# Graph network forward pass: message layers, attention and convolutions over edges

A Trainium2 kernel in raw Bass, and a series of changes to it. Each change is traced through the code, then its result is given.

The kernel runs five message layers in a `Fori` plus a last call, then attention and graph-convolution passes over 65536 edges in 64 octets of eight 128-edge tiles. In `edge_pass` the Pool engine gathers node rows into the 16-slot `ring`, the vector engine builds one-hot matrices in `S`, the tensor engine multiplies them with `ring` into `psA`, and the vector engine adds each result to a block of `AGG`. `node_phase` is a software pipeline over 32 node blocks: transposes, matmuls, a vector step and, where `store` is given, a DMA from the two-slot buffer `tab` to a table in DRAM. Counting semaphores that never reset order the engines inside a Block, several of them seeded at setup so that a first use finds its buffer free. Between Blocks the Block end orders the engines.

## The inputs

The reference program's inputs, by name, type and shape:

~~~text
x: float32 [4096, 256]
src: int32 [65536]
dst: int32 [65536]
edge_attr_16: float32 [65536, 16]
edge_weight: float32 [65536]
L0_gnn_vn_emb0: float32 [256]
L0_gnn_We: float32 [5, 16, 256]
L0_gnn_be: float32 [5, 256]
L0_gnn_W1: float32 [5, 256, 512]
L0_gnn_b1: float32 [5, 512]
L0_gnn_W2: float32 [5, 512, 256]
L0_gnn_b2: float32 [5, 256]
L0_gnn_bn_g: float32 [5, 256]
L0_gnn_bn_b: float32 [5, 256]
L0_gnn_bn_m: float32 [5, 256]
L0_gnn_bn_v: float32 [5, 256]
L0_gnn_Wv1: float32 [4, 256, 256]
L0_gnn_bv1: float32 [4, 256]
L0_gnn_vn_g: float32 [4, 256]
L0_gnn_vn_b: float32 [4, 256]
L0_gnn_vn_m: float32 [4, 256]
L0_gnn_vn_v: float32 [4, 256]
L0_gnn_Wv2: float32 [4, 256, 256]
L0_gnn_bv2: float32 [4, 256]
L1_gnn_W_rel: float32 [256, 256]
L1_gnn_b_rel: float32 [256]
L1_gnn_W_root: float32 [256, 256]
L1_gnn_gamma: float32 [256]
L1_gnn_beta: float32 [256]
L2_gnn_W: float32 [256, 256]
L2_gnn_att_src: float32 [8, 32]
L2_gnn_att_dst: float32 [8, 32]
L2_gnn_bias: float32 [256]
L3_gnn_W1: float32 [256, 256]
L3_gnn_b1: float32 [256]
L3_gnn_W2: float32 [256, 256]
L3_gnn_b2: float32 [256]
L3_gnn_W3: float32 [256, 256]
L3_gnn_b3: float32 [256]
~~~

## The kernel

This version passes the check below. Parts that the changes do not touch are left out, as marked.

~~~python
import numpy as np
import concourse.bass as bass
from concourse import mybir
from contextlib import ExitStack
F32 = mybir.dt.float32
I32 = mybir.dt.int32
ALU = mybir.AluOpType
ACT = mybir.ActivationFunctionType
AX = mybir.AxisListType
P = 128
N = 4096
D = 256
E = 65536
FE = 16
L = 5
DH = 2 * D
HEADS = 8
C = D // HEADS
NB = N // P
NT = E // P
U = 8
NO = NT // U
NG = NO // 2
RING = 2 * U
GW = D + HEADS
AW = D + HEADS + 1
RW = AW + 3
EPS = 1e-5
BIG = 1e38
PLAIN, MESSAGE, WEIGHTED, ATTEND = range(4)
DVE, PE = mybir.EngineType.DVE, mybir.EngineType.PE
def build(nc, x, src, dst, edge_attr, edge_weight, vn_emb0, We, be, W1, b1, W2, b2, bn_g, bn_b, bn_m, bn_v,
# ... lines 33 to 35 left out
    with ctx:
        def sb(name, shape, dt=F32):
            return ctx.enter_context(nc.sbuf_tensor(name, shape, dt))
        def pb(name, shape):
            return ctx.enter_context(nc.psum_tensor(name, shape, F32))
        def sem(name):
            return ctx.enter_context(nc.semaphore(name))
        node_table = nc.dram_tensor("node_table", [N, D], F32, kind="Internal").ap()
        att_table = nc.dram_tensor("att_table", [N, GW], F32, kind="Internal").ap()
        score_table = nc.dram_tensor("score_table", [N, HEADS], F32, kind="Internal").ap()
        target_table = nc.dram_tensor("target_table", [N, 2 * HEADS], F32, kind="Internal").ap()
        range_scratch = nc.dram_tensor("range_scratch", [NO, 2], I32, kind="Internal").ap()
        H = sb("H", [P, NB * D])
        AGG = sb("AGG", [P, NB * AW])
        EAT = sb("EAT", [P, NO * P])
        Y = EAT
# ... lines 52 to 54 left out
        S = sb("S", [P, U, P])
# ... lines 56 to 114 left out
        onehot_used = sem("onehot_used")
        unit_added = sem("unit_added")
        enc_staged = sem("enc_staged")
        encoded = sem("encoded")
        pre_added = sem("pre_added")
        message = sem("message")
        logits = sem("logits")
        exps = sem("exps")
        weighed = sem("weighed")
        d16_ready = sem("d16_ready")
        scoresT = sem("scoresT")
        runs_ready = sem("runs_ready")
        runsT = sem("runsT")
        picks_ready = sem("picks_ready")
        t_in = sem("t_in")
        t_done = sem("t_done")
        t_copied = sem("t_copied")
        hid_done = sem("hid_done")
        hid_relu = sem("hid_relu")
        o_done = sem("o_done")
        o_used = sem("o_used")
        tab_ready = sem("tab_ready")
        stored = [sem("stored0"), sem("stored1")]
        stored_s = [sem("stored_s0"), sem("stored_s1")]
        par = sem("par")
        sq = sem("sq")
        sqp = sem("sqp")
        loads_seen = sem("loads_seen")
        nd = nc.vector.alloc_register("units_dve")
        npe = nc.tensor.alloc_register("units_pe")
        def flat(ap):
            return ap.rearrange("p a b -> p (a b)")
        def copied(o, i):
            return nc.vector.tensor_scalar(o, i, 1.0, None, ALU.mult)
        def row_bcast(ap):
            return ap.partition_broadcast(P)
        def span_of(eng, h):
            lo = eng.value_load(span_row[0:1, bass.ds(2 * h, 1)], min_val=0, max_val=NB - 1)
            cnt = eng.value_load(span_row[0:1, bass.ds(2 * h + 1, 1)], min_val=1, max_val=NB)
            return lo, cnt
        def edge_pass(kind, k, l=0, loads=None):
            width = AW if kind == ATTEND else D
            gw = GW if kind == ATTEND else D
            table = att_table if kind == ATTEND else node_table
            with nc.Block() as block:
                @block.sync
                def _(sp):
                    if loads:
                        loads(sp)
                @block.gpsimd
                def _(pool):
                    with pool.Fori(0, NG) as i:
                        for half in range(2):
                            r = slice(U * half, U * half + U)
                            cols = bass.ds(RING * i + U * half, U)
                            pool.wait_ge(octet_free, NO * k + 2 * i + 1 + half)
                            nc.gpsimd.tensor_copy(idx[:, r], src_i[:, cols])
                            if kind == ATTEND:
                                nc.gpsimd.tensor_copy(idx_d[:, r], dst_i[:, cols])
                            pool.drain()
                            for q in range(U * half, U * half + U):
                                nc.gpsimd.indirect_dma_start(
                                    ring[:, q, 0:gw], None, table,
                                    bass.IndirectOffsetOnAxis(ap=idx[:, q:q + 1], axis=0)).then_inc(gathered[q], 16)
                                if kind == ATTEND:
                                    nc.gpsimd.indirect_dma_start(
                                        gt[:, q, :], None, target_table,
                                        bass.IndirectOffsetOnAxis(ap=idx_d[:, q:q + 1], axis=0)
                                    ).then_inc(gathered_d[q], 16)
                @block.tensor
                def _(pe):
                    with pe.Fori(0, NG) as i:
                        for half in range(2):
                            o = NO * l + 2 * i + half
                            if kind == MESSAGE:
                                pe.wait_ge(enc_staged, o + 1)
                                pe.wait_ge(pre_added, U * o)
                                for g in range(U // 2):
                                    nc.tensor.matmul(psE[:, 512 * g:512 * g + 512], el[:, half, :],
                                                     WeBig[:, 512 * g:512 * g + 512],
                                                     start=True, stop=True).then_inc(encoded, 1)
                            _, cnt = span_of(pe, 2 * i + half)
                            with pe.Fori(0, cnt) as _j:
                                c = pe.snap(npe)
                                pe.wait_ge(unit_added, c)
                                for u in range(U):
                                    q = U * half + u
                                    if kind == MESSAGE:
                                        pe.wait_ge(message, U * o + u + 1)
                                    elif kind == ATTEND:
                                        pe.wait_ge(weighed, U * (2 * i + half) + u + 1)
                                    else:
                                        pe.wait_ge(gathered[q], 16 * (NG * k + i + 1))
                                    pe.wait_ge(onehot_ready, c + u + 1)
                                    mm = nc.tensor.matmul(psA[:, 0:width], S[:, u, :], ring[:, q, 0:width],
                                                          start=(u == 0), stop=(u == U - 1))
                                    mm.then_inc(onehot_used, 1)
                                pe.reg_add(npe, npe, U)
                            pe.drain().then_inc(octet_free, 1)
                @block.scalar
                def _(act):
                    if kind == MESSAGE:
                        with act.Fori(0, NG) as i:
                            for half in range(2):
                                o = NO * l + 2 * i + half
                                act.wait_ge(encoded, U + 4 * (o - 1))
                                nc.scalar.copy(el[:, half, :], EAT[:, bass.ds((2 * i + half) * P, P)]
                                               ).then_inc(enc_staged, 1)
                                for u in range(U):
                                    q = U * half + u
                                    act.wait_ge(pre_added, U * o + u + 1)
                                    nc.scalar.activation(ring[:, q, 0:D], ring[:, q, 0:D], ACT.Relu
                                                         ).then_inc(message, 1)
                    if kind == ATTEND:
                        with act.Fori(0, NG) as i:
                            for half in range(2):
                                act.wait_ge(logits, 2 * i + half + 1)
                                nc.scalar.activation(ring[:, U * half:U * half + U, D:GW], al[:, :, :], ACT.Exp
                                                     ).then_inc(exps, 1)
                @block.vector
                def _(dve):
                    nc.vector.memset(AGG[:, :], 0.0)
                    dve.drain()
                    with dve.Fori(0, NG) as i:
                        for half in range(2):
                            h = 2 * i + half
                            o = NO * l + h
                            if kind == MESSAGE:
                                for u in range(U):
                                    q = U * half + u
                                    dve.wait_ge(gathered[q], 16 * (NG * k + i + 1))
                                    dve.wait_ge(encoded, 4 * o + u // 2 + 1 + U)
                                    nc.vector.tensor_tensor(ring[:, q, 0:D], ring[:, q, 0:D],
                                                            psE[:, D * u:D * u + D], ALU.add).then_inc(pre_added, 1)
                            if kind == ATTEND:
                                for u in range(U):
                                    q = U * half + u
                                    dve.wait_ge(gathered[q], 16 * (NG * k + i + 1))
                                    dve.wait_ge(gathered_d[q], 16 * (i + 1))
                                r = slice(U * half, U * half + U)
                                nc.vector.tensor_tensor(al[:, :, :], ring[:, r, D:GW], gt[:, r, 0:HEADS], ALU.add)
                                dve.drain()
                                nc.vector.scalar_tensor_tensor(al[:, :, :], al[:, :, :], 0.2, al[:, :, :],
                                                               ALU.mult, ALU.max)
                                dve.drain()
                                nc.vector.tensor_tensor(al[:, :, :], al[:, :, :], gt[:, r, HEADS:2 * HEADS],
                                                        ALU.subtract).then_inc(logits, 1)
                                dve.wait_ge(exps, h + 1)
                                for u in range(U):
                                    q = U * half + u
                                    hv = ring[:, q, 0:D].rearrange("p (h c) -> p h c", h=HEADS)
                                    nc.vector.tensor_tensor(
                                        hv, hv, ring[:, q, D:GW].unsqueeze(2).to_broadcast([P, HEADS, C]),
                                        ALU.mult).then_inc(weighed, 1)
                            lo, cnt = span_of(dve, h)
                            with dve.Fori(0, cnt) as j:
                                c = dve.snap(nd)
                                blk = nc.s_assert_within(lo + j, 0, NB - 1,
                                                         skip_runtime_bounds_check_because="lo + cnt <= NB")
                                for u in range(U):
                                    dve.wait_ge(onehot_used, c + u + 1)
                                    t = U * h + u
                                    nc.vector.tensor_scalar(
                                        S[:, u, :], iota[:, bass.ds(blk * P, P)], dst_f[:, bass.ds(t, 1)],
                                        weight[:, bass.ds(t, 1)] if kind == WEIGHTED else None,
                                        ALU.is_equal, ALU.mult if kind == WEIGHTED else ALU.bypass
                                    ).then_inc(onehot_ready, 1)
                                dve.wait_ge(onehot_used, c + 2 * U)
                                dve.wait_ge(unit_added, c)
                                a = AGG[:, bass.ds(blk * AW, width)]
                                nc.vector.tensor_tensor(a, a, psA[:, 0:width], ALU.add).then_inc(unit_added, U)
                                dve.reg_add(nd, nd, U)
        def max_pass(k):
            with nc.Block() as block:
                @block.gpsimd
                def _(pool):
                    with pool.Fori(0, NG) as i:
                        pool.wait_ge(scoresT, i)
                        nc.gpsimd.tensor_copy(idx[:, :], src_i[:, bass.ds(RING * i, RING)])
                        pool.drain()
                        for q in range(RING):
                            nc.gpsimd.indirect_dma_start(
                                gs[:, HEADS * q:HEADS * q + HEADS], None, score_table,
                                bass.IndirectOffsetOnAxis(ap=idx[:, q:q + 1], axis=0)).then_inc(gathered[q], 16)
                @block.tensor
                def _(pe):
                    with pe.Fori(0, NG) as i:
                        for q in range(RING):
                            pe.wait_ge(gathered[q], 16 * (NG * k + i + 1))
                        pe.wait_ge(d16_ready, i + 1)
                        nc.tensor.transpose(psE[:, 0:P], gs[:, :], ident[:, :])
                        nc.tensor.transpose(psE[:, 512:512 + P], d16[:, :], ident[:, :]).then_inc(scoresT, 1)
                        pe.wait_ge(runs_ready, i + 1)
                        nc.tensor.transpose(psE[:, 1024:1024 + P], run[:, :], ident[:, :])
                        nc.tensor.transpose(psE[:, 1536:1536 + P], last[:, :], ident[:, :]).then_inc(runsT, 1)
                        pe.wait_ge(picks_ready, i + 1)
                        for half in range(2):
                            _, cnt = span_of(pe, 2 * i + half)
                            with pe.Fori(0, cnt) as _j:
                                c = pe.snap(npe)
                                pe.wait_ge(unit_added, c)
                                for u in range(U):
                                    pe.wait_ge(onehot_ready, c + u + 1)
                                    nc.tensor.matmul(psA[:, (HEADS + 1) * u:(HEADS + 1) * (u + 1)], S[:, u, :],
                                                     picks[:, U * half + u, :], start=True, stop=True
                                                     ).then_inc(onehot_used, 1)
                                pe.reg_add(npe, npe, U)
                            pe.drain().then_inc(octet_free, 1)
                @block.vector
                def _(dve):
                    nc.vector.memset(DTp[:, 0:P], -1.0)
                    nc.vector.memset(DTp[:, 2 * P:3 * P], -2.0)
                    nc.vector.memset(GTp[:, 0:P], 0.0)
                    nc.vector.tensor_copy(a_max[:, :, :], a_src[:, :, :])
                    dve.drain()
                    uns = dve.value_load(unsorted_i[0:1, 0:1], min_val=0, max_val=1)
                    am = flat(a_max[:, :, :])
                    GT, DT = GTp[:, P:2 * P], DTp[:, P:2 * P]
                    with dve.Fori(0, NG) as i:
                        dve.wait_ge(scoresT, i)
                        copied(d16[:, :].rearrange("p (q h) -> p q h", h=HEADS),
                               dst_f[:, bass.ds(RING * i, RING)].unsqueeze(2).to_broadcast([P, RING, HEADS])
                               ).then_inc(d16_ready, 1)
                        dve.wait_ge(scoresT, i + 1)
                        nc.vector.tensor_copy(GT, psE[:, 0:P])
                        nc.vector.tensor_copy(DT, psE[:, 512:512 + P])
                        dve.drain()
                        with dve.If(uns > 0):
                            nc.vector.tensor_copy(run[:, :], GT)
                            nc.vector.memset(last[:, :], 1.0)
                            dve.drain()
                            with dve.Fori(1, P) as s:
                                nc.vector.tensor_tensor(pen[:, :], DT, DTp[:, bass.ds(P - s, P)], ALU.is_equal)
                                dve.drain()
                                nc.vector.tensor_scalar(pen[:, :], pen[:, :], 1.0, BIG, ALU.subtract, ALU.mult)
                                dve.drain()
                                nc.vector.tensor_tensor(pen[:, :], pen[:, :], GTp[:, bass.ds(P - s, P)], ALU.add)
                                dve.drain()
                                nc.vector.tensor_tensor(run[:, :], run[:, :], pen[:, :], ALU.max)
                                dve.drain()
                                nc.vector.tensor_tensor(pen[:, :], DT, DTp[:, bass.ds(s + P, P)], ALU.not_equal)
                                dve.drain()
                                nc.vector.tensor_tensor(last[:, :], last[:, :], pen[:, :], ALU.mult)
# ... lines 358 to 373 left out
                        for half in range(2):
                            h = 2 * i + half
                            lo, cnt = span_of(dve, h)
                            with dve.Fori(0, cnt) as j:
# ... lines 378 to 396 left out
                                nc.vector.tensor_tensor(a, a, cmax[:, :], ALU.max)
                                dve.drain().then_inc(unit_added, U)
                                dve.reg_add(nd, nd, U)
        def staged(eng, *stages):
            for b in range(2):
                for s, stage in enumerate(stages):
                    if b >= s:
                        stage(b - s, (b - s) % 2, (b - s) // 2)
            with eng.Fori(1, NB // 2) as j:
                for q in range(2):
                    for s, stage in enumerate(stages):
                        stage(2 * j + (q - s), (q - s) % 2, j + (q - s) // 2)
            for b in range(NB, NB + 2):
                for s, stage in enumerate(stages):
                    if b - s < NB:
                        stage(b - s, (b - s) % 2, (b - s) // 2)
        turned = (psT, psV)
        def result_of(q):
            return psE[:, 512 * (2 + q):512 * (2 + q) + D]
        def node_phase(m, pre, post, hidden=False, second=False, bias=False, store=None, st=0, pool_post=None,
                       loads=None):
            def ready(b):
                return NB * m + b + 3
            def free(b):
                return NB * m + b + 1
            def rest(b, q, hb):
                pass
            with nc.Block() as block:
                @block.sync
                def _(sp):
                    if loads:
                        loads(sp)
                    def put(b, q, hb):
                        sp.wait_ge(tab_ready, NB * st + b + 1)
                        store(sp, b, q).then_inc(stored[q], 16)
                    if store:
                        staged(sp, put)
                        for q in range(2):
                            sp.wait_ge(stored[q], 16 * (NB // 2) * (st + 1))
                        sp.sem_inc(loads_seen, 1)
                @block.gpsimd
                def _(pool):
                    def add(b, q, hb):
                        pool.wait_ge(o_used, ready(b))
                        pool.wait_ge(stored[q], 16 * ((NB // 2) * st + hb))
                        pool_post(pool, b, q).then_inc(tab_ready, 1)
                    if pool_post:
                        staged(pool, add)
                @block.vector
                def _(dve):
                    def before(b, q, hb):
                        dve.wait_ge(t_done, free(b))
                        pre(dve, b, q).then_inc(t_in, 1)
                    def after(b, q, hb):
                        dve.wait_ge(o_done, ready(b))
                        if store and not pool_post:
                            dve.wait_ge(stored[q], 16 * ((NB // 2) * st + hb))
                        post(dve, b, q).then_inc(o_used, 1)
                        if store and not pool_post:
                            dve.drain().then_inc(tab_ready, 1)
                    if hidden:
                        staged(dve, before, rest, after)
                    else:
                        staged(dve, before, after)
                @block.tensor
                def _(pe):
                    def turn(b, q, hb):
                        pe.wait_ge(t_in, ready(b))
                        pe.wait_ge(t_copied, free(b))
                        for f in range(2):
                            ins = nc.tensor.transpose(turned[q][:, P * f:P * f + P],
                                                      tin[:, q, P * f:P * f + P], ident[:, :])
                        if second:
                            for f in range(2):
                                ins = nc.tensor.transpose(turned[q][:, D + P * f:D + P * f + P],
                                                          tin2[:, q, P * f:P * f + P], ident[:, :])
                        ins.then_inc(t_done, 1)
                    def hid(b, q, hb):
                        pe.wait_ge(t_copied, ready(b))
                        pe.wait_ge(hid_relu, free(b))
                        for j in range(4):
                            for f in range(2):
                                ins = nc.tensor.matmul(psE[:, 512 * q + P * j:512 * q + P * j + P],
                                                       w1_sb[:, f, P * j:P * j + P], tT[:, q, P * f:P * f + P],
                                                       start=(f == 0), stop=(f == 1))
                        ins.then_inc(hid_done, 1)
                    def result(b, q, hb):
                        pe.wait_ge(hid_relu if hidden else t_copied, ready(b))
                        pe.wait_ge(o_used, free(b))
                        terms = ([(hT[:, q, P * j:P * j + P], w2_sb[:, j, :]) for j in range(4)] if hidden else
                                 [(tT[:, q, P * f:P * f + P], wa_sb[:, f, :]) for f in range(2)])
                        if second:
                            terms += [(tT2[:, q, P * f:P * f + P], wb_sb[:, f, :]) for f in range(2)]
                        if bias:
                            terms.append((ones[0:1, :], bias_row[0:1, :]))
                        for n, (a, w) in enumerate(terms):
                            ins = nc.tensor.matmul(result_of(q), a, w,
                                                   start=(n == 0), stop=(n == len(terms) - 1))
                        ins.then_inc(o_done, 1)
                    if hidden:
                        staged(pe, turn, hid, result)
                    else:
                        staged(pe, turn, result)
                        pe.sem_inc(hid_done, NB)
                @block.scalar
                def _(act):
                    def copy(b, q, hb):
                        act.wait_ge(t_done, ready(b))
                        act.wait_ge(hid_done if hidden else o_done, free(b))
                        ins = nc.scalar.copy(tT[:, q, :], turned[q][:, 0:D])
                        if second:
                            ins = nc.scalar.copy(tT2[:, q, :], turned[q][:, D:2 * D])
                        ins.then_inc(t_copied, 1)
                    def relu(b, q, hb):
                        act.wait_ge(hid_done, ready(b))
                        act.wait_ge(o_done, free(b))
                        for j in range(4):
                            ins = nc.scalar.activation(hT[:, q, P * j:P * j + P],
                                                       psE[:, 512 * q + P * j:512 * q + P * j + P],
                                                       ACT.Relu, bias=b1_col[:, j:j + 1])
                        ins.then_inc(hid_relu, 1)
                    if hidden:
                        staged(act, copy, relu)
                    else:
                        staged(act, copy)
        def on_vector(steps):
            with nc.Block() as block:
                @block.vector
                def _(dve):
                    for step in steps:
                        step()
                        dve.drain()
        def on_scalar(steps):
            with nc.Block() as block:
                @block.scalar
                def _(act):
                    for step in steps:
                        step()
                        act.drain()
        def on_tensor(steps):
            with nc.Block() as block:
                @block.tensor
                def _(pe):
                    for step in steps:
                        step()
        def blk(t, b, w=D, pitch=D):
            return t[:, bass.ds(b * pitch, w)] if not isinstance(b, int) else t[:, b * pitch:b * pitch + w]
        def whole(t, w=D, pitch=D):
            return t[:, 0:NB * pitch].rearrange("p (b f) -> p b f", f=pitch)[:, :, 0:w]
        def over(row, nb=NB):
            return row.unsqueeze(1).to_broadcast([P, nb, D])
# ... lines 548 to 550 left out
                def _(sp):
                    copy_in(sp, block_copied, block_count, *copies)
# ... lines 553 to 558 left out
            sp.wait_ge(s, count[0])
        node_view = node_table.rearrange("(b p) f -> p b f", p=P)
        dma_block((src_i[:, :].rearrange("p (h u) -> p h u", u=U), src.rearrange("(h p u) -> p h u", p=P, u=U)),
                  (dst_i[:, :].rearrange("p (h u) -> p h u", u=U), dst.rearrange("(h p u) -> p h u", p=P, u=U)),
                  (weight[:, :].rearrange("p (h u) -> p h u", u=U),
                   edge_weight.rearrange("(h p u) -> p h u", p=P, u=U)),
                  (whole(H), x.rearrange("(b p) f -> p b f", p=P)),
                  (vn[:, :], row_bcast(vn_emb0)))
        iota_t = AGG[:, 0:N].bitcast(I32)
        with nc.Block() as block:
            @block.gpsimd
            def _(pool):
                nc.gpsimd.iota(iota_t, pattern=[[1, N]], base=0, channel_multiplier=0)
                nc.gpsimd.iota(iota_i[:, :], pattern=[[1, P]], base=0, channel_multiplier=-1)
            @block.tensor
            def _(pe):
                pe.reg_mov(npe, 0)
                pe.sem_inc(octet_free, 2)
                pe.sem_inc(onehot_used, U)
                pe.sem_inc(encoded, 8)
                for s in (t_in, t_done, t_copied, hid_done, hid_relu, o_done, o_used):
                    pe.sem_inc(s, 2)
            @block.vector
            def _(dve):
                dve.reg_mov(nd, 0)
                nc.vector.memset(ones[:, :], 1.0)
                nc.vector.memset(eps[:, :], EPS)
                nc.vector.memset(WeBig[:, :], 0.0)
                nc.vector.memset(ring[:, :, AW - 1:AW], 1.0)
                nc.vector.tensor_copy(dst_f[:, :], dst_i[:, :])
        blk_t = AGG[:, N:N + NT].bitcast(I32)
        on_vector([
            lambda: nc.vector.tensor_copy(iota[:, :], iota_t),
            lambda: nc.vector.tensor_scalar(ident[:, :], iota_i[:, :], 0.0, None, ALU.is_equal),
            lambda: nc.vector.tensor_scalar(blk_t, dst_i[:, :], P.bit_length() - 1, None, ALU.arith_shift_right),
            lambda: nc.vector.tensor_reduce(small[:, 0:NO], blk_t.rearrange("p (h u) -> p h u", u=U), AX.X, ALU.min),
            lambda: nc.vector.tensor_reduce(small[:, NO:2 * NO], blk_t.rearrange("p (h u) -> p h u", u=U),
                                            AX.X, ALU.max),
        ])
# ... lines 598 to 629 left out
            def _(pe):
                for g in range(NO // 4):
                    if g >= 4:
                        pe.wait_ge(eat_c, g - 3)
                    for c in range(4):
                        ins = nc.tensor.transpose(psE[:, 512 * (g % 4) + P * c:512 * (g % 4) + P * c + P],
                                                  AGG[:, (4 * g + c) * P:(4 * g + c + 1) * P], ident[:, :])
                    ins.then_inc(eat_t, 1)
            @block.vector
            def _(dve):
                for g in range(NO // 4):
                    dve.wait_ge(eat_t, g + 1)
                    nc.vector.tensor_copy(EAT[:, 512 * g:512 * g + 512], psE[:, 512 * (g % 4):512 * (g % 4) + 512]
                                          ).then_inc(eat_c, 1)
        def load_we(sp, s, value, l):
            for u in range(U):
                sp.dma_start(WeBig[FE * u:FE * u + FE, D * u:D * u + D], at(We, l)).then_inc(s, 16)
            sp.dma_start(be_row[:, :], row_bcast(at(be, l))).then_inc(s, 16)
            sp.wait_ge(s, value)
            sp.sem_inc(loads_seen, 1)
        def at(t, l):
            return t[bass.ds(l, 1)].squeeze(0) if not isinstance(l, int) else t[l]
        we_loaded = sem("we_loaded")
        with nc.Block() as block:
            @block.sync
            def _(sp):
                load_we(sp, we_loaded, 16 * (U + 1), 0)
        on_vector([
            lambda: nc.vector.tensor_tensor(whole(H), whole(H), over(vn[:, :]), ALU.add),
            lambda: nc.vector.tensor_tensor(whole(AGG), whole(H), over(be_row[:, :]), ALU.add),
        ])
        dma_block((node_view, whole(AGG)))
        layer_loaded = sem("layer_loaded")
        v_pe, v_dve, v_act = sem("v_pe"), sem("v_dve"), sem("v_act")
        ROWS = 8
        def layer(l, last_layer):
            def loads(sp):
                n = 0
                for o, i in ([(w1_sb[:, :, :], at(W1, l).rearrange("(f p) n -> p f n", p=P)),
                              (w2_sb[:, :, :], at(W2, l).rearrange("(f p) n -> p f n", p=P)),
                              (rows[:, 0, :], row_bcast(at(bn_v, l))), (rows[:, 1, :], row_bcast(at(bn_g, l))),
                              (rows[:, 2, :], row_bcast(at(bn_m, l))), (rows[:, 3, :], row_bcast(at(bn_b, l))),
                              (rows[:, 4, :], row_bcast(at(b2, l)))] +
                             [(b1_col[:, j:j + 1], at(b1, l)[P * j:P * j + P].unsqueeze(1)) for j in range(4)]):
                    sp.dma_start(o, i).then_inc(layer_loaded, 16)
                    n += 1
                sp.wait_ge(layer_loaded, 16 * n * (l + 1))
                sp.sem_inc(loads_seen, 1)
            edge_pass(MESSAGE, l, l, loads)
            if not last_layer:
                with nc.Block() as block:
                    @block.sync
                    def _(sp):
                        virtual_loads(sp, l)
                    @block.tensor
                    def _(pe):
                        for b in range(NB):
                            ins = nc.tensor.matmul(psV[:, 0:D], ones[:, :], H[:, D * b:D * b + D],
                                                   start=(b == 0), stop=(b == NB - 1))
            on_scalar([lambda: nc.scalar.activation(rows[:, 0, :], rows[:, 0, :], ACT.Sqrt, bias=eps[:, 0:1])] +
                      ([] if last_layer else
                       [lambda: nc.scalar.activation(vrows[:, 0, :], vrows[:, 0, :], ACT.Sqrt, bias=eps[:, 0:1])]))
            on_vector([
                lambda: nc.vector.reciprocal(rows[:, 0, :], rows[:, 0, :]),
                lambda: nc.vector.tensor_tensor(scale_row[:, :], rows[:, 0, :], rows[:, 1, :], ALU.mult),
                lambda: nc.vector.tensor_tensor(bias_row[:, :], rows[:, 4, :], rows[:, 2, :], ALU.subtract),
                lambda: nc.vector.tensor_tensor(bias_row[:, :], bias_row[:, :], scale_row[:, :], ALU.mult),
# ... lines 697 to 727 left out
            def pre(dve, b, q):
                return nc.vector.tensor_tensor(tin[:, q, :], blk(H, b), blk(AGG, b, D, agg_pitch), ALU.add)
            def post(dve, b, q):
                h = blk(H, b)
                if last_layer:
                    return nc.vector.tensor_tensor(blk(AGG, b, D, agg_pitch), result_of(q), h, ALU.add)
                nc.vector.scalar_tensor_tensor(h, result_of(q), 0.0, h, ALU.max, ALU.add)
                dve.drain()
                return nc.vector.tensor_tensor(h, h, vn[:, :], ALU.add)
            def table_rows(pool, b, q):
                return nc.gpsimd.tensor_tensor(tab[:, q, 0:D], blk(H, b), be_row[:, :], ALU.add)
            def store(sp, b, q):
                return sp.dma_start(node_rows(b), tab[:, q, 0:D])
            if last_layer:
                node_phase(l, pre, post, hidden=True, bias=True)
            else:
                with nc.Block() as block:
                    @block.sync
                    def _(sp):
                        load_we(sp, we_loaded, 16 * (U + 1) * (l + 2), l + 1)
                node_phase(l, pre, post, hidden=True, bias=True, store=store, st=l, pool_post=table_rows)
        agg_pitch = AW
        def node_rows(b):
            return node_table[bass.ds(b * P, P), :] if not isinstance(b, int) else node_table[b * P:b * P + P, :]
        vrows = sb("vrows", [P, 6, D])
        tin2 = sb("tin2", [P, 2, D])
        virtual_loaded = sem("virtual_loaded")
        def virtual_loads(sp, l):
            n = 0
            for o, i in [(wa_sb[:, :, :], at(Wv1, l).rearrange("(f p) n -> p f n", p=P)),
                         (wb_sb[:, :, :], at(Wv2, l).rearrange("(f p) n -> p f n", p=P)),
                         (vrows[:, 0, :], row_bcast(at(vn_v, l))), (vrows[:, 1, :], row_bcast(at(vn_g, l))),
                         (vrows[:, 2, :], row_bcast(at(vn_m, l))), (vrows[:, 3, :], row_bcast(at(vn_b, l))),
                         (vrows[:, 4, :], row_bcast(at(bv1, l))), (vrows[:, 5, :], row_bcast(at(bv2, l)))]:
                sp.dma_start(o, i).then_inc(virtual_loaded, 16)
                n += 1
            sp.wait_ge(virtual_loaded, 16 * n * (l + 1))
            sp.sem_inc(loads_seen, 1)
        with nc.Fori(0, L - 1) as l:
            layer(l, False)
        layer(L - 1, True)
        def layer_norm():
            with nc.Block() as block:
                @block.vector
                def _(dve):
                    with dve.Fori(0, NB // 2) as j:
                        for q in range(2):
                            b = 2 * j + q
                            nc.vector.bn_stats(flat(stats[:, :, :])[:, bass.ds(b * 6, 6)],
                                               AGG[:, bass.ds(b * AW, D)])
                    dve.drain()
                    for b in range(NB):
                        nc.vector.bn_aggr(mv[:, b, :], stats[:, b, :])
            on_scalar([lambda: nc.scalar.activation(rstd[:, :], mv[:, :, 1:2].rearrange("p b o -> p (b o)"),
                                                    ACT.Sqrt, bias=eps[:, 0:1])])
            with nc.Block() as block:
                @block.vector
                def _(dve):
                    nc.vector.reciprocal(rstd[:, :], rstd[:, :])
                    dve.drain()
                    with dve.Fori(0, NB // 2) as j:
                        for q in range(2):
                            b = 2 * j + q
                            nc.vector.tensor_scalar(H[:, bass.ds(b * D, D)], AGG[:, bass.ds(b * AW, D)],
                                                    flat(mv[:, :, :])[:, bass.ds(b * 2, 1)],
                                                    rstd[:, bass.ds(b, 1)], ALU.subtract, ALU.mult)
# ... lines 794 to 798 left out
        def col_w(w):
            return w.rearrange("(f p) n -> p f n", p=P)
        def second_loads(sp):
            copy_in(sp, block_copied, block_count, (w1_sb[:, :, 0:D], col_w(W_rel)), (w1_sb[:, :, D:2 * D], col_w(W_root)),
                    (bias_row[:, :], row_bcast(b_rel)), (rows[:, 0, :], row_bcast(gamma)),
                    (rows[:, 1, :], row_bcast(beta)))
# ... lines 805 to 812 left out
        def pre_second(dve, b, q):
            copied(tin2[:, q, :], blk(H, b))
            dve.drain()
            return copied(tin[:, q, :], blk(AGG, b, D, AW))
        def to_agg(dve, b, q):
            return copied(blk(AGG, b, D, AW), result_of(q))
# ... lines 819 to 842 left out
        def pre_h(dve, b, q):
            return copied(tin[:, q, :], blk(H, b))
# ... lines 845 to 858 left out
        def store_att(sp, b, q):
            t = att_table[bass.ds(b * P, P), :] if not isinstance(b, int) else att_table[b * P:b * P + P, :]
            return sp.dma_start(t, tab[:, q, :])
        node_phase(L + 1, pre_h, post_att, store=store_att, st=L - 1)
        dma_block((score_table.rearrange("(b p) h -> p b h", p=P), a_src[:, :, :]))
        max_pass(L + 1)
# ... lines 865 to 897 left out
        def dv(b):
            return dinv[:, bass.ds(b, 1)] if not isinstance(b, int) else dinv[:, b:b + 1]
# ... lines 900 to 905 left out
        def post_conv(dve, b, q):
            nc.vector.tensor_scalar(tab[:, q, 0:D], result_of(q), dv(b), None, ALU.mult)
            return nc.vector.tensor_scalar(blk(Y, b), result_of(q), dv(b), None, ALU.mult)
        def store_conv(sp, b, q):
            return sp.dma_start(node_rows(b), tab[:, q, 0:D])
        for n, (w, bb) in enumerate(((gW1, gb1), (gW2, gb2), (gW3, gb3))):
            dma_block((wa_sb[:, :, :], col_w(w)))
            node_phase(L + 2 + n, pre_conv if n else pre_h, post_conv, store=store_conv, st=L + n)
            dma_block((rows[:, 0, :], row_bcast(bb)))
            edge_pass(PLAIN, L + 3 + n)
# ... lines 916 to 923 left out
_INS = ["x", "src", "dst", "edge_attr_16", "edge_weight", "L0_gnn_vn_emb0", "L0_gnn_We", "L0_gnn_be", "L0_gnn_W1",
# ... lines 925 to 929 left out
def kernel(**inputs):
# ... lines 931 to 934 left out
    for name in _INS:
        a = np.ascontiguousarray(inputs[name])
        arrays[f"in_{name}"] = a
        args.append(nc.dram_tensor(f"in_{name}", a.shape, mybir.dt.from_np(a.dtype), kind="ExternalInput").ap())
    args.append(nc.dram_tensor("out_dram", [N, D], F32, kind="ExternalOutput").ap())
# ... lines 940 to 943 left out
~~~

## The check

Each version is built for the chip and then run in the instruction-level simulator with its race detector on. The run must end, and the outputs must be finite and agree with the reference within bounds. A version can fail by a data race (a PSUM bank conflict among them), a semaphore race, a deadlock, NaN or inf, wrong values, a read of memory that it has not written, or a refusal by the build. The simulator fills memory that was never written with NaN and refuses most reads of bytes that still belong to an earlier tile.

## Change 1, to the kernel above

~~~diff
--- before.py
+++ after.py
@@ -135,7 +135,6 @@
         o_used = sem("o_used")
         tab_ready = sem("tab_ready")
         stored = [sem("stored0"), sem("stored1")]
-        stored_s = [sem("stored_s0"), sem("stored_s1")]
         par = sem("par")
         sq = sem("sq")
         sqp = sem("sqp")
@@ -188,7 +187,7 @@
                             o = NO * l + 2 * i + half
                             if kind == MESSAGE:
                                 pe.wait_ge(enc_staged, o + 1)
-                                pe.wait_ge(pre_added, U * o)
+                                pe.wait_ge(pre_added, U * o + U)
                                 for g in range(U // 2):
                                     nc.tensor.matmul(psE[:, 512 * g:512 * g + 512], el[:, half, :],
                                                      WeBig[:, 512 * g:512 * g + 512],
@@ -196,7 +195,7 @@
                             _, cnt = span_of(pe, 2 * i + half)
                             with pe.Fori(0, cnt) as _j:
                                 c = pe.snap(npe)
-                                pe.wait_ge(unit_added, c)
+                                pe.wait_ge(unit_added, c + U)
                                 for u in range(U):
                                     q = U * half + u
                                     if kind == MESSAGE:
@@ -222,7 +221,7 @@
                                                ).then_inc(enc_staged, 1)
                                 for u in range(U):
                                     q = U * half + u
-                                    act.wait_ge(pre_added, U * o + u + 1)
+                                    act.wait_ge(pre_added, U * o + U + u + 1)
                                     nc.scalar.activation(ring[:, q, 0:D], ring[:, q, 0:D], ACT.Relu
                                                          ).then_inc(message, 1)
                     if kind == ATTEND:
@@ -280,7 +279,7 @@
                                         ALU.is_equal, ALU.mult if kind == WEIGHTED else ALU.bypass
                                     ).then_inc(onehot_ready, 1)
                                 dve.wait_ge(onehot_used, c + 2 * U)
-                                dve.wait_ge(unit_added, c)
+                                dve.wait_ge(unit_added, c + U)
                                 a = AGG[:, bass.ds(blk * AW, width)]
                                 nc.vector.tensor_tensor(a, a, psA[:, 0:width], ALU.add).then_inc(unit_added, U)
                                 dve.reg_add(nd, nd, U)
@@ -289,7 +288,7 @@
                 @block.gpsimd
                 def _(pool):
                     with pool.Fori(0, NG) as i:
-                        pool.wait_ge(scoresT, i)
+                        pool.wait_ge(scoresT, i + 1)
                         nc.gpsimd.tensor_copy(idx[:, :], src_i[:, bass.ds(RING * i, RING)])
                         pool.drain()
                         for q in range(RING):
@@ -312,7 +311,7 @@
                             _, cnt = span_of(pe, 2 * i + half)
                             with pe.Fori(0, cnt) as _j:
                                 c = pe.snap(npe)
-                                pe.wait_ge(unit_added, c)
+                                pe.wait_ge(unit_added, c + U)
                                 for u in range(U):
                                     pe.wait_ge(onehot_ready, c + u + 1)
                                     nc.tensor.matmul(psA[:, (HEADS + 1) * u:(HEADS + 1) * (u + 1)], S[:, u, :],
@@ -331,11 +330,11 @@
                     am = flat(a_max[:, :, :])
                     GT, DT = GTp[:, P:2 * P], DTp[:, P:2 * P]
                     with dve.Fori(0, NG) as i:
-                        dve.wait_ge(scoresT, i)
+                        dve.wait_ge(scoresT, i + 1)
                         copied(d16[:, :].rearrange("p (q h) -> p q h", h=HEADS),
                                dst_f[:, bass.ds(RING * i, RING)].unsqueeze(2).to_broadcast([P, RING, HEADS])
                                ).then_inc(d16_ready, 1)
-                        dve.wait_ge(scoresT, i + 1)
+                        dve.wait_ge(scoresT, i + 2)
                         nc.vector.tensor_copy(GT, psE[:, 0:P])
                         nc.vector.tensor_copy(DT, psE[:, 512:512 + P])
                         dve.drain()
@@ -432,7 +431,7 @@
                     if store:
                         staged(sp, put)
                         for q in range(2):
-                            sp.wait_ge(stored[q], 16 * (NB // 2) * (st + 1))
+                            sp.wait_ge(stored[q], 16 * ((NB // 2) * (st + 1) + 1))
                         sp.sem_inc(loads_seen, 1)
                 @block.gpsimd
                 def _(pool):
@@ -450,7 +449,7 @@
                     def after(b, q, hb):
                         dve.wait_ge(o_done, ready(b))
                         if store and not pool_post:
-                            dve.wait_ge(stored[q], 16 * ((NB // 2) * st + hb))
+                            dve.wait_ge(stored[q], 16 * ((NB // 2) * st + hb + 1))
                         post(dve, b, q).then_inc(o_used, 1)
                         if store and not pool_post:
                             dve.drain().then_inc(tab_ready, 1)
@@ -575,7 +574,12 @@
                 pe.reg_mov(npe, 0)
                 pe.sem_inc(octet_free, 2)
                 pe.sem_inc(onehot_used, U)
-                pe.sem_inc(encoded, 8)
+                pe.sem_inc(encoded, U)
+                pe.sem_inc(unit_added, U)
+                pe.sem_inc(pre_added, U)
+                pe.sem_inc(scoresT, 1)
+                pe.sem_inc(stored[0], 16)
+                pe.sem_inc(stored[1], 16)
                 for s in (t_in, t_done, t_copied, hid_done, hid_relu, o_done, o_used):
                     pe.sem_inc(s, 2)
             @block.vector
~~~

The change seeds `unit_added`, `pre_added`, `scoresT` and `stored` at setup, raises waits on them in `edge_pass`, `max_pass` and `node_phase`, and deletes `stored_s`. Two things are to be checked: whether the Relu waits on `pre_added` still name the add of their own `ring` slot, and whether `pool_post` in `add` writes `tab[:, q]` only after the earlier store from that slot has completed.

`pre_added` starts at 8 and gains 8 per octet. The Relu of slot `u` in octet `o` waits for `U * o + U + u + 1`: the seed, 8 for each earlier octet, and `u + 1` adds of its own. In octet 0, slot 0, that is 9, which only the first add produces. The Relu waits name the right add.

`stored[q]` starts at 16, and each `put` of slot `q` adds 16 when its DMA out of slot `q` of `tab` completes. The waits in `after` and at the end of the sync block carry the extra 16. The wait in `add` is still `16 * ((NB // 2) * st + hb)`. With `st = 0`, block 0 writes `tab[:, 0]` at `hb = 0`, and block 2 writes the same slot at `hb = 1`, asking for 16.

The seed meets that 16 by itself. The store of block 0 would bring the count to 32, and nothing on Pool asks for 32 before that write. The other wait, `o_used`, speaks only of the vector engine. Pool's `table_rows` add for block 2 therefore overwrites `tab[:, 0, 0:D]` while the SP store of block 0 may still be reading it: a data race.

Verdict: it fails with a data race.

Result: the version failed with a data race.

~~~text
RaceCondition: Single-core race (core 0)
WRITE(tab) without proper synchronization with prior op READ(tab) that updates stored0 to 32, but this WRITE only waited on stored0 >= 0. The prior op is SDMA packets on HWDGE queue of SP (qSPDynamicHW) engines 0,1,2,3,4,5,6,7,8,9,10,11,12,13,14,15 (#46 on engine 0).
Prior Instruction I-1670 :  SP DMACopy wait:S[tab_ready]>=R[SP_tmp_1667] out=[dt.float32@node_table_set:[[256, 128], [1, 256]]] in=[dt.float32@tab_set:[[528, 128], [1, 256]]] queue=qSPDynamicHW mode=Copy oob_is_err=True cce_op=AluOpType.bypass single_packet=False ant_dge_precooked=True  update:S[stored0]+=16
[cut]
~~~

## Change 2, to the kernel above

~~~diff
--- before.py
+++ after.py
@@ -135,7 +135,6 @@
         o_used = sem("o_used")
         tab_ready = sem("tab_ready")
         stored = [sem("stored0"), sem("stored1")]
-        stored_s = [sem("stored_s0"), sem("stored_s1")]
         par = sem("par")
         sq = sem("sq")
         sqp = sem("sqp")
@@ -188,7 +187,7 @@
                             o = NO * l + 2 * i + half
                             if kind == MESSAGE:
                                 pe.wait_ge(enc_staged, o + 1)
-                                pe.wait_ge(pre_added, U * o)
+                                pe.wait_ge(pre_added, U * o + U)
                                 for g in range(U // 2):
                                     nc.tensor.matmul(psE[:, 512 * g:512 * g + 512], el[:, half, :],
                                                      WeBig[:, 512 * g:512 * g + 512],
@@ -196,7 +195,7 @@
                             _, cnt = span_of(pe, 2 * i + half)
                             with pe.Fori(0, cnt) as _j:
                                 c = pe.snap(npe)
-                                pe.wait_ge(unit_added, c)
+                                pe.wait_ge(unit_added, c + U)
                                 for u in range(U):
                                     q = U * half + u
                                     if kind == MESSAGE:
@@ -222,7 +221,7 @@
                                                ).then_inc(enc_staged, 1)
                                 for u in range(U):
                                     q = U * half + u
-                                    act.wait_ge(pre_added, U * o + u + 1)
+                                    act.wait_ge(pre_added, U * o + U + u + 1)
                                     nc.scalar.activation(ring[:, q, 0:D], ring[:, q, 0:D], ACT.Relu
                                                          ).then_inc(message, 1)
                     if kind == ATTEND:
@@ -280,7 +279,7 @@
                                         ALU.is_equal, ALU.mult if kind == WEIGHTED else ALU.bypass
                                     ).then_inc(onehot_ready, 1)
                                 dve.wait_ge(onehot_used, c + 2 * U)
-                                dve.wait_ge(unit_added, c)
+                                dve.wait_ge(unit_added, c + U)
                                 a = AGG[:, bass.ds(blk * AW, width)]
                                 nc.vector.tensor_tensor(a, a, psA[:, 0:width], ALU.add).then_inc(unit_added, U)
                                 dve.reg_add(nd, nd, U)
@@ -331,11 +330,11 @@
                     am = flat(a_max[:, :, :])
                     GT, DT = GTp[:, P:2 * P], DTp[:, P:2 * P]
                     with dve.Fori(0, NG) as i:
-                        dve.wait_ge(scoresT, i)
+                        dve.wait_ge(scoresT, i + 1)
                         copied(d16[:, :].rearrange("p (q h) -> p q h", h=HEADS),
                                dst_f[:, bass.ds(RING * i, RING)].unsqueeze(2).to_broadcast([P, RING, HEADS])
                                ).then_inc(d16_ready, 1)
-                        dve.wait_ge(scoresT, i + 1)
+                        dve.wait_ge(scoresT, i + 2)
                         nc.vector.tensor_copy(GT, psE[:, 0:P])
                         nc.vector.tensor_copy(DT, psE[:, 512:512 + P])
                         dve.drain()
@@ -432,13 +431,13 @@
                     if store:
                         staged(sp, put)
                         for q in range(2):
-                            sp.wait_ge(stored[q], 16 * (NB // 2) * (st + 1))
+                            sp.wait_ge(stored[q], 16 * ((NB // 2) * (st + 1) + 1))
                         sp.sem_inc(loads_seen, 1)
                 @block.gpsimd
                 def _(pool):
                     def add(b, q, hb):
                         pool.wait_ge(o_used, ready(b))
-                        pool.wait_ge(stored[q], 16 * ((NB // 2) * st + hb))
+                        pool.wait_ge(stored[q], 16 * ((NB // 2) * st + hb + 1))
                         pool_post(pool, b, q).then_inc(tab_ready, 1)
                     if pool_post:
                         staged(pool, add)
@@ -450,7 +449,7 @@
                     def after(b, q, hb):
                         dve.wait_ge(o_done, ready(b))
                         if store and not pool_post:
-                            dve.wait_ge(stored[q], 16 * ((NB // 2) * st + hb))
+                            dve.wait_ge(stored[q], 16 * ((NB // 2) * st + hb + 1))
                         post(dve, b, q).then_inc(o_used, 1)
                         if store and not pool_post:
                             dve.drain().then_inc(tab_ready, 1)
@@ -575,7 +574,12 @@
                 pe.reg_mov(npe, 0)
                 pe.sem_inc(octet_free, 2)
                 pe.sem_inc(onehot_used, U)
-                pe.sem_inc(encoded, 8)
+                pe.sem_inc(encoded, U)
+                pe.sem_inc(unit_added, U)
+                pe.sem_inc(pre_added, U)
+                pe.sem_inc(scoresT, 1)
+                pe.sem_inc(stored[0], 16)
+                pe.sem_inc(stored[1], 16)
                 for s in (t_in, t_done, t_copied, hid_done, hid_relu, o_done, o_used):
                     pe.sem_inc(s, 2)
             @block.vector
~~~

The change seeds `unit_added`, `pre_added`, `scoresT` and `stored` at setup, raises waits on them in `edge_pass`, `max_pass` and `node_phase`, and deletes `stored_s`. Two things are to be checked: whether the gathers into `gs` in `max_pass` start only after the previous iteration's transposes have read it, and whether the `max_pass` matmuls overwrite `psA` only after the vector engine has finished with the previous unit.

In `max_pass` the tensor engine increments `scoresT` once per iteration, after its transposes of `gs` and `d16`, and the seed adds 1. The vector waits became `i + 1` and `i + 2`, but Pool's is still `pool.wait_ge(scoresT, i)`. At `i = 1` it asks for 1, which the seed gives before any transpose.

Pool therefore enters iteration 1 as soon as it has issued the sixteen gathers of iteration 0. Its first instruction there, `nc.gpsimd.tensor_copy(idx[:, :], ...)`, rewrites the indices that those gathers read through `idx[:, q:q + 1]`. A gather reports through `gathered[q]`, on which this Pool loop never waits, and the Trainium skill's DMA page names the completion semaphore as the ordering a kernel author has. The write to `idx` races with the gathers; new gathers into `gs` ahead of the transposes would follow.

For `psA`, the wait is `pe.wait_ge(unit_added, c)`. At unit n, `c` is 8n, and the seed plus n - 1 units already makes 8n, so this wait is one unit short. The tensor engine reaches it only after `gathered`, `d16_ready`, `runs_ready` and `picks_ready`, and its matmuls also wait for `onehot_ready` of their own unit, which the vector engine raises only after its reads of `psA` for the previous unit, so the race is the one on `idx`.

Verdict: it fails with a data race.

Result: the version failed with a data race.

~~~text
RaceCondition: Single-core race (core 0)
WRITE(idx) without proper synchronization with prior op READ(idx) that updates gathered0 to 3088, but this WRITE only waited on gathered0 >= 3072.
Prior Instruction I-5041 :  PL DMACopy out=[dt.float32@gs_set:[[128, 128], [1, 8]]] in=[dt.float32@score_table_set:[[8, 4096], [1, 8]], dt.int32@idx_set:[[16, 128], [1, 1]], R[Pool_last_index_5039]] queue=qPoolDynamic mode=Copy oob_is_err=True cce_op=AluOpType.bypass single_packet=False ant_dge_precooked=False  update:S[gathered0]+=16
Current Instruction I-5031 :  PL TensorCopy out=[dt.int32@idx_set:[[16, 128], [1, 16]]] in=[dt.int32@src_i_set:R[Pool_tmp_5036][[512, 128], [1, 16]]] 
~~~

## Change 3, to the kernel above

~~~diff
--- before.py
+++ after.py
@@ -135,7 +135,6 @@
         o_used = sem("o_used")
         tab_ready = sem("tab_ready")
         stored = [sem("stored0"), sem("stored1")]
-        stored_s = [sem("stored_s0"), sem("stored_s1")]
         par = sem("par")
         sq = sem("sq")
         sqp = sem("sqp")
@@ -196,7 +195,7 @@
                             _, cnt = span_of(pe, 2 * i + half)
                             with pe.Fori(0, cnt) as _j:
                                 c = pe.snap(npe)
-                                pe.wait_ge(unit_added, c)
+                                pe.wait_ge(unit_added, c + U)
                                 for u in range(U):
                                     q = U * half + u
                                     if kind == MESSAGE:
@@ -222,7 +221,7 @@
                                                ).then_inc(enc_staged, 1)
                                 for u in range(U):
                                     q = U * half + u
-                                    act.wait_ge(pre_added, U * o + u + 1)
+                                    act.wait_ge(pre_added, U * o + U + u + 1)
                                     nc.scalar.activation(ring[:, q, 0:D], ring[:, q, 0:D], ACT.Relu
                                                          ).then_inc(message, 1)
                     if kind == ATTEND:
@@ -280,7 +279,7 @@
                                         ALU.is_equal, ALU.mult if kind == WEIGHTED else ALU.bypass
                                     ).then_inc(onehot_ready, 1)
                                 dve.wait_ge(onehot_used, c + 2 * U)
-                                dve.wait_ge(unit_added, c)
+                                dve.wait_ge(unit_added, c + U)
                                 a = AGG[:, bass.ds(blk * AW, width)]
                                 nc.vector.tensor_tensor(a, a, psA[:, 0:width], ALU.add).then_inc(unit_added, U)
                                 dve.reg_add(nd, nd, U)
@@ -289,7 +288,7 @@
                 @block.gpsimd
                 def _(pool):
                     with pool.Fori(0, NG) as i:
-                        pool.wait_ge(scoresT, i)
+                        pool.wait_ge(scoresT, i + 1)
                         nc.gpsimd.tensor_copy(idx[:, :], src_i[:, bass.ds(RING * i, RING)])
                         pool.drain()
                         for q in range(RING):
@@ -312,7 +311,7 @@
                             _, cnt = span_of(pe, 2 * i + half)
                             with pe.Fori(0, cnt) as _j:
                                 c = pe.snap(npe)
-                                pe.wait_ge(unit_added, c)
+                                pe.wait_ge(unit_added, c + U)
                                 for u in range(U):
                                     pe.wait_ge(onehot_ready, c + u + 1)
                                     nc.tensor.matmul(psA[:, (HEADS + 1) * u:(HEADS + 1) * (u + 1)], S[:, u, :],
@@ -331,11 +330,11 @@
                     am = flat(a_max[:, :, :])
                     GT, DT = GTp[:, P:2 * P], DTp[:, P:2 * P]
                     with dve.Fori(0, NG) as i:
-                        dve.wait_ge(scoresT, i)
+                        dve.wait_ge(scoresT, i + 1)
                         copied(d16[:, :].rearrange("p (q h) -> p q h", h=HEADS),
                                dst_f[:, bass.ds(RING * i, RING)].unsqueeze(2).to_broadcast([P, RING, HEADS])
                                ).then_inc(d16_ready, 1)
-                        dve.wait_ge(scoresT, i + 1)
+                        dve.wait_ge(scoresT, i + 2)
                         nc.vector.tensor_copy(GT, psE[:, 0:P])
                         nc.vector.tensor_copy(DT, psE[:, 512:512 + P])
                         dve.drain()
@@ -432,13 +431,13 @@
                     if store:
                         staged(sp, put)
                         for q in range(2):
-                            sp.wait_ge(stored[q], 16 * (NB // 2) * (st + 1))
+                            sp.wait_ge(stored[q], 16 * ((NB // 2) * (st + 1) + 1))
                         sp.sem_inc(loads_seen, 1)
                 @block.gpsimd
                 def _(pool):
                     def add(b, q, hb):
                         pool.wait_ge(o_used, ready(b))
-                        pool.wait_ge(stored[q], 16 * ((NB // 2) * st + hb))
+                        pool.wait_ge(stored[q], 16 * ((NB // 2) * st + hb + 1))
                         pool_post(pool, b, q).then_inc(tab_ready, 1)
                     if pool_post:
                         staged(pool, add)
@@ -450,7 +449,7 @@
                     def after(b, q, hb):
                         dve.wait_ge(o_done, ready(b))
                         if store and not pool_post:
-                            dve.wait_ge(stored[q], 16 * ((NB // 2) * st + hb))
+                            dve.wait_ge(stored[q], 16 * ((NB // 2) * st + hb + 1))
                         post(dve, b, q).then_inc(o_used, 1)
                         if store and not pool_post:
                             dve.drain().then_inc(tab_ready, 1)
@@ -575,7 +574,12 @@
                 pe.reg_mov(npe, 0)
                 pe.sem_inc(octet_free, 2)
                 pe.sem_inc(onehot_used, U)
-                pe.sem_inc(encoded, 8)
+                pe.sem_inc(encoded, U)
+                pe.sem_inc(unit_added, U)
+                pe.sem_inc(pre_added, U)
+                pe.sem_inc(scoresT, 1)
+                pe.sem_inc(stored[0], 16)
+                pe.sem_inc(stored[1], 16)
                 for s in (t_in, t_done, t_copied, hid_done, hid_relu, o_done, o_used):
                     pe.sem_inc(s, 2)
             @block.vector
~~~

The change seeds `unit_added`, `pre_added`, `scoresT` and `stored` at setup, raises waits on them in `edge_pass`, `max_pass` and `node_phase`, and deletes `stored_s`. Two things are to be checked: whether the MESSAGE matmuls overwrite `psE` only after the vector adds of the previous octet have read it, and whether the `scoresT` waits in `max_pass` keep each `gs` gather behind the transposes that read `gs`.

In octet `o` the four MESSAGE matmuls rewrite all 2048 columns of `psE`, which the vector adds of octet `o - 1` read. The direct wait `pe.wait_ge(pre_added, U * o)` was not raised, and with a seed of 8 it leaves the last octet's adds open. The other wait is `pe.wait_ge(enc_staged, o + 1)`. The scalar engine makes that increment with its copy into `el` for octet `o`, which follows in its stream the Relus of octet `o - 1`. The last of those waits for `pre_added` at `U * (o - 1) + U + 8` = 8o + 8: the seed plus all 8o earlier adds. So `enc_staged` orders the overwrite.

In `max_pass`, Pool now waits for `i + 1`, the seed plus one increment from each of iterations 0 to `i - 1`. That increment rides on the transpose of `d16`, issued after the transpose of `gs`. The Trainium skill's PSUM page says matmuls complete in program order, and a transpose is one, so `gs` has been read. The tensor engine had waited on all sixteen `gathered[q]` before it, so `idx` is free as well.

The three `stored` waits in `node_phase` each rose by 16 and the three `unit_added` waits shown by `U`, matching those seeds.

Verdict: it passes the check.

Result: the version passed the check.

## Change 4, on top of change 3

~~~diff
--- before.py
+++ after.py
@@ -187,7 +187,7 @@
                             o = NO * l + 2 * i + half
                             if kind == MESSAGE:
                                 pe.wait_ge(enc_staged, o + 1)
-                                pe.wait_ge(pre_added, U * o)
+                                pe.wait_ge(pre_added, U * o + U)
                                 for g in range(U // 2):
                                     nc.tensor.matmul(psE[:, 512 * g:512 * g + 512], el[:, half, :],
                                                      WeBig[:, 512 * g:512 * g + 512],
@@ -279,7 +279,7 @@
                                         ALU.is_equal, ALU.mult if kind == WEIGHTED else ALU.bypass
                                     ).then_inc(onehot_ready, 1)
                                 dve.wait_ge(onehot_used, c + 2 * U)
-                                dve.wait_ge(unit_added, c + U)
+                                dve.wait_ge(unit_added, c)
                                 a = AGG[:, bass.ds(blk * AW, width)]
                                 nc.vector.tensor_tensor(a, a, psA[:, 0:width], ALU.add).then_inc(unit_added, U)
                                 dve.reg_add(nd, nd, U)
~~~

In `edge_pass`, the tensor engine's `pre_added` wait rises from `U * o` to `U * o + U`, and the vector engine's `unit_added` wait before its add falls from `c + U` to `c`. Two things are to be checked: whether each add reads a block of `AGG` only after the previous add to it has landed, and whether the `pre_added` wait is satisfiable at every octet, the first included.

Unit n has `c` = 8n on both engines, since `nd` and `npe` start at 0 and step by `U`. `unit_added` is 8 + 8n once n adds have landed, so `dve.wait_ge(unit_added, c)` by itself allows add n - 1 to be outstanding. Just above it stands `dve.wait_ge(onehot_used, c + 2 * U)`, 8n + 16: the seed of 8, the 8n matmuls of earlier units and all eight of unit n. Those eight run behind `pe.wait_ge(unit_added, c + U)`, 8n + 8, which needs all n earlier adds complete. Add n therefore reads `AGG` after add n - 1 has landed, whichever block both touch.

`pre_added` is seeded with 8, so octet 0 passes at `U * o + U` = 8. At a later octet the wait asks for 8o + 8, the seed and the 8o adds of earlier octets. Before reaching it, the tensor engine ran at least one unit of octet `o - 1`, because `cnt` has `min_val=1`. That unit waited for the `message` of `u = 7`, whose Relu waited for `pre_added` at 8o + 8. The wait is already met on arrival, so it cannot block.

Verdict: it passes the check.

Result: the version passed the check.
